# A change to a kernel

A Trainium2 kernel in raw Bass. Each change is traced through the code before it is run; then its result is given, and at the end why.

## The inputs

From the reference program:

~~~python
kernel_name = 'mk_xattn_ffn_d1_seqx_r2_1de055'
~~~

The reference program's inputs, by name, type and shape:

~~~text
x: float32 [2, 1024, 2048]
pos_BxS: int32 [2, 1024]
ctx_1024: float32 [2, 2048, 512]
L0_xattn_attn_read_w: float32 [512, 3, 4]
L0_xattn_attn_read_g: float32 [1536]
L0_xattn_attn_read_b: float32 [1536]
L0_xattn_qkv_w: float32 [3, 512, 512]
L0_xattn_attn_wod_w: float32 [520, 512]
L0_xattn_attn_wab_w: float32 [112, 512]
L0_xattn_attn_wab_b: float32 [112]
L0_xattn_attn_du_w: float32 [512, 8]
L0_xattn_attn_du_b: float32 [512]
L0_xattn_mlp_read_w: float32 [512, 2, 4]
L0_xattn_mlp_read_g: float32 [1024]
L0_xattn_mlp_read_b: float32 [1024]
L0_xattn_mlp_wod_w: float32 [520, 2048]
L0_xattn_mlp_wab_w: float32 [112, 2048]
L0_xattn_mlp_wab_b: float32 [112]
L0_xattn_mlp_du_w: float32 [512, 8]
L0_xattn_mlp_du_b: float32 [512]
L0_ffn_weight_q: int32 [2048, 2048]
L0_ffn_scale: float32 [2048, 32]
L0_ffn_zp: float32 [2048, 32]
L0_ffn_bias: float32 [2048]
~~~

## The kernel

This version passes the check below. Parts that the changes do not touch are left out, as marked.

~~~python
import math
from contextlib import ExitStack
import numpy as np
import concourse.bass as bass
from concourse import mybir
F32 = mybir.dt.float32
F32R = mybir.dt.float32r
I32 = mybir.dt.int32
BF16 = mybir.dt.bfloat16
ALU = mybir.AluOpType
ACT = mybir.ActivationFunctionType
AX = mybir.AxisListType.X
ds = bass.ds
P = 128
# ... lines 15 to 19 left out
DR = 8
NH, HD = 16, 32
M = 2048
NA = (C - 1) * RH
NAB = NA + C * RH
NW = H + DR + NAB
G = 64
EPS = 1e-5
TILES = T // P
KD, KH, KM = D // P, H // P, M // P
# ... lines 30 to 38 left out
        self.reg, self.off, self.tiles = reg, off, tiles
# ... lines 40 to 51 left out
def steps(eng, tiles, depth, unroll, body, peel=0, start=0, after=None):
    head = -(-max(depth, peel) // unroll) * unroll
    turns = (tiles - head) // unroll
    for s in range(start, head):
        body(Step(None, s, tiles), s % unroll, lambda d, s=s: 0 <= s - d < tiles)
    if turns:
        with eng.Fori(0, turns) as i:
            base = i * unroll
            for j in range(unroll):
                body(Step(base, head + j, tiles), j, lambda d: True)
    for s in range(head + turns * unroll, tiles + depth):
        body(Step(None, s, tiles), s % unroll, lambda d, s=s: 0 <= s - d < tiles)
        if after is not None and s >= tiles:
            after(s - tiles)
# ... lines 66 to 81 left out
    def sem(name):
        handle = nc.alloc_semaphore(name=tag + name)
        TAKEN.append(handle)
        return handle
    return sb, ps, sem
def shelf(nc, tag, start, end):
    at = start
    def put(name, shape, dt=F32):
        nonlocal at
        handle = nc.alloc_sbuf_tensor_at(tag + name, shape, dt, offset=at)
        at += -(-4 * math.prod(shape[1:]) // 32) * 32
        assert at <= end, (tag, name, at, end)
        return handle
    return put
# ... lines 96 to 98 left out
def spread(ap, *dims):
    return ap.broadcast_to(list(dims))
def build_constants(nc, ctx, io):
    sb, ps, sem = allocators(nc, ctx, "c_")
    k = {}
    k["ident"] = sb("ident", [P, P])
# ... lines 105 to 107 left out
    k["settled"] = sem("settled")
    with ExitStack() as c:
        sb2, _, sem = allocators(nc, c, "c_")
# ... lines 111 to 135 left out
def build_qkv(nc, io, k, zone):
    HD2 = HD // 2
    with ExitStack() as ctx:
        _, _, sem = allocators(nc, ctx, "s1_")
        O = 3
        OW = O * HD
        sb = shelf(nc, "s1_", zone["keep"], zone["tables"])
        wh = sb("q_wh", [P, KH, O * H], F32R)
        brow = sb("q_brow", [P, O * H], F32R)
        spf = sb("q_spf", [P, KD, OW])
        sb = shelf(nc, "s1_", zone["tables"] + 4 * zone["slot"], zone["end"])
        wl = sb("q_wl", [P, KH, O * H], F32R)
        wsum = sb("q_wsum", [P, KD * OW])
        c64 = sb("q_c64", [P, P], F32R)
# ... lines 150 to 152 left out
        more = sb
# ... lines 154 to 159 left out
        rw = sb("q_rw", [P, KD, O])
        m32 = sb("q_m32", [P, HD])
# ... lines 162 to 168 left out
        w_in, small_in, blk, dve_w, act_w, pe_w, d = (sem(n) for n in
# ... lines 170 to 231 left out
        def low_weights(dve):
            for o in range(O):
                for kt in range(KH):
                    cols = slice(o * H, (o + 1) * H)
                    dve.wait_ge(act_w, o * KH + kt + 1)
                    dve.scalar_tensor_tensor(wl[:, kt, cols], wraw[:, kt, cols], gam[:, o, kt:kt + 1],
                                             wh[:, kt, cols], ALU.mult, ALU.subtract).then_inc(wl_ok, 1)
            dve.wait_ge(pe_w, 3)
            dve.tensor_copy(brow[:], psQ[:].rearrange("p o n -> p (o n)")).then_inc(brow_ok, 1)
            dve.wait_ge(brow_ok, 1)
            dve.tensor_tensor(brow[64:P, :], psQ[64:P].rearrange("p o n -> p (o n)"), brow[64:P, :],
                              ALU.subtract).then_inc(brow_ok, 1)
        def high_weights(act):
            act.wait_ge(small_in, 64)
# ... lines 246 to 250 left out
            act.wait_ge(w_in, 16)
# ... lines 252 to 266 left out
        def bias_rows(pe):
            pe.wait_ge(dve_w, 2)
            pe.wait_ge(w_in, 16)
# ... lines 270 to 276 left out
        sb = shelf(nc, "s1_", zone["tables"], zone["tables"] + 4 * zone["slot"])
        xt = sb("q_xt", [P, 2, KD, P])
        xc = sb("q_xc", [P, 2, D])
        hs = more("q_hs", [P, D])
        sh = more("q_sh", [P, 2])
        yr = more("q_yr", [P, KD, OW])
        yn = more("q_yn", [P, O, H])
        yth = more("q_yth", [P, O, KH, P], F32R)
        ytl = more("q_ytl", [P, O, KH, P], F32R)
        bst = more("q_bst", [P, 4, 6])
        bsy = more("q_bsy", [P, O, 6])
        mv = more("q_mv", [P, O, 2])
# ... lines 289 to 299 stand in the diff
        Y_LESS, Y_AGG, Y_VAR, Y_INV, Y_SQ = 2, 8, 9, 10, 11
        x_in = [sem(f"x_in{p}") for p in range(2)]
# ... lines 302 to 315 left out
        def sync(sp, after):
            def body(s, p, live):
                if live(2):
                    sp.wait_ge(hs_ok, count(s - 2, 1, 1))
                    sp.sem_inc(k["settled"], 1)
                    sp.dma_start(io["hsD"][ds((s - 2).at(P), P), :], hs[:]).then_inc(hs_out, 16)
                if live(0):
                    if (s - 2).exists():
                        sp.wait_ge(y_mm, count(s - 2, 4, 4))
                    sp.sem_inc(k["settled"], 1)
                    tok = s.at(P)
                    sp.dma_start(xt[:, p], io["xT"][:, :, ds(tok, P)]).then_inc(x_in[p], 16)
                    sp.dma_start(xc[:, p], io["xP"][ds(tok, P), :]).then_inc(x_in[p], 16)
                    if at_slot(s, 0):
                        sp.dma_start(wraw[:], io["wqkv"]).then_inc(w_in, 16)
                if live(4):
                    sp.wait_ge(qt_hi, count(s - 4, 2, 2))
                    sp.sem_inc(k["settled"], 1)
                    sp.wait_ge(qt_lo, count(s - 4, 2, 2))
                    sp.sem_inc(k["settled"], 1)
                    b_, kt_ = place(s - 4)
                    for side in range(2):
                        for hl, buf in ((0, qth), (1, qtl)):
                            dst = io["qkT"][side, hl].rearrange("(g p) t -> p g t", p=P)
                            dst = dst[:, ds(b_ * KH, KH), ds(kt_ * P, P)]
                            sp.dma_start(dst, buf[:, side].bitcast(F32)).then_inc(qk_out, 16)
            load_small(sp)
            steps(sp, TILES, 4, 2, body, after=after)
# ... lines 344 to 352 left out
        def scalar(act):
            def hi_y(s, o):
# ... lines 355 to 357 left out
                act.activation(yth[:, o], y_bank[o][:], ACT.Copy).then_inc(yt_hi, 1)
# ... lines 359 to 404 left out
        def tensor(pe):
# ... lines 406 to 465 left out
            def body(s, p, live):
# ... lines 467 to 488 left out
                if live(2):
# ... lines 490 to 496 stand in the diff
            def lo_qk(s, r):
                dve.wait_ge(qt_hi, count(s - 3, 2, r + 1))
                dve.tensor_tensor(qtl[:, r], qk_bank[r][:], qth[:, r], ALU.subtract).then_inc(qt_lo, 1)
            def less_mean(s, half):
# ... lines 501 to 505 left out
                dve.scalar_tensor_tensor(yr[:, tiles].rearrange("p (b t) n -> p b (t n)", b=2),
                                         wsum[:].rearrange("p (h b n) -> p h b n", h=2, b=2)[:, half],
                                         sx[:, 1 - p_of(s), 1:2], psY[:, :, 0:4 * OW], ALU.mult, ALU.add)\
# ... lines 509 to 511 left out
            def x_statistics(s, p):
# ... lines 513 to 516 left out
                dve.sem_inc(k["settled"], 1)
                dve.bn_aggr(sx[:, p, 3:5], bst[:]).then_inc(x_norm, 1)
                dve.wait_ge(x_norm, count(s, 8, X_AGG))
                dve.tensor_scalar(sx[:, p, 0:1], sx[:, p, 4:5], EPS, None, ALU.add).then_inc(x_norm, 1)
                dve.tensor_scalar(sx[:, p, 1:2], sx[:, p, 3:4], -1.0, None, ALU.mult).then_inc(x_norm, 1)
                dve.wait_ge(x_norm, count(s, 8, X_EPS))
                dve.reciprocal(sx[:, p, 2:3], sx[:, p, 0:1]).then_inc(x_norm, 1)
            def body(s, p, live):
# ... lines 525 to 538 left out
                if live(1):
# ... lines 540 to 543 left out
                    dve.sem_inc(k["settled"], 1)
# ... lines 545 to 547 left out
                    dve.tensor_scalar(sy[:, 0], mv[:, :, 1], sx[:, 1 - p, 2:3], EPS, ALU.mult, ALU.add).then_inc(y_norm, 1)
# ... lines 549 to 551 left out
                    dve.tensor_scalar(sy[:, 1], sy[:, 4], sx[:, 1 - p, 2:3], None, ALU.mult).then_inc(y_norm, 1)
# ... lines 553 to 555 left out
                if live(2):
# ... lines 557 to 562 left out
                    dve.tensor_tensor(ra[:].rearrange("p (n j) -> p n j", j=HD2), src,
                                      spread(cos.unsqueeze(1), P, 2 * 2 * NH, HD2), ALU.mult).then_inc(rot_ab, 1)
                    swapped = psQ[:, 0:2].rearrange("p s (n x j) -> p (s n) x j", x=2, j=HD2)[:, :, ::-1, :]
                    dve.tensor_tensor(rb[:].rearrange("p (n x j) -> p n x j", x=2, j=HD2), swapped,
                                      spread(sin.rearrange("p (x j) -> p x j", x=2).unsqueeze(1),
                                             P, 2 * NH, 2, HD2), ALU.mult).then_inc(rot_ab, 1)
                if live(3):
# ... lines 570 to 576 stand in the diff
            sp.wait_ge(x_norm, 8 * TILES)
        def stored(sp, tiles):
# ... lines 579 to 581 left out
        def projected(eng):
# ... lines 583 to 589 left out
        def added(eng, tiles):
            eng.wait_ge(rot, tiles)
        def values_made(act):
            act.wait_ge(v_ok, TILES)
        return dict(sync=sync, tensor=tensor, scalar=scalar, gpsimd=gpsimd, vector=vector, rows_read=rows_read, stored=stored,
                    state_stored=state_stored, projected=projected, reads_out=reads_out, banks_out=banks_out,
                    values_made=values_made, added=added)
def build_attention(nc, io, k, zone, qkv):
    with ExitStack() as ctx:
        _, _, sem = allocators(nc, ctx, "s2_")
# ... lines 600 to 636 left out
        av_mm, o_ok = sem("av_mm"), sem("o_ok")
        o_out = [sem(f"o_out{i}") for i in range(2)]
        LAST = 4
        def load(sp, s, p):
            if (s - 4).exists():
                sp.wait_ge(x_mm, count(s - 4, PK, PK))
            sp.sem_inc(k["settled"], 1)
            at = ds(s.at(HD), HD)
            for dst, parts in ((qa, ((0, 0), (0, 0), (0, 1))), (ka, ((1, 0), (1, 1), (1, 0)))):
                for j, (side, hl) in enumerate(parts):
                    sp.dma_start(dst[j * HD:(j + 1) * HD, p, :].bitcast(F32),
                                 io["qkT"][side, hl, at, :]).then_inc(in_[p], 16)
        def sync_ahead(sp, i):
            if i == 1:
                qkv["rows_read"](sp)
# ... lines 652 to 660 stand in the diff
                    qkv["state_stored"](sp)
                if live(0):
                    load(sp, s, p)
                if live(2):
                    sp.wait_ge(mt_lo, count(s - 2, 1, 1))
                    sp.sem_inc(k["settled"], 1)
                    slot = (s.off - 2) % RING
                    for hl in range(2):
                        sp.dma_start(qa[K3 + hl:K3 + hl + 1, slot, :].bitcast(F32).rearrange("o (q j) -> o q j", j=P),
                                     mt[hl][:]).then_inc(m_in, 16)
                if live(5):
                    sp.wait_ge(o_ok, count(s - 5, 2, 2))
                    sp.sem_inc(k["settled"], 1)
                    r, at = (p + 1) % 2, ds((s - 5).at(HD), HD)
                    for half in range(2):
# ... lines 676 to 683 stand in the diff
                sp.wait_ge(o_out[r], 16 * 3 * heads // 2)
        def tensor(pe):
            def scores(s, p, g):
# ... lines 687 to 691 left out
                for qi, off in rows[g]:
                    at, kk = off, 0
# ... lines 694 to 706 left out
            def turn_max(s, slot):
                pe.wait_ge(mx_ok, count(s - 1, QT, QT))
                pe.transpose(psX[slot % 2][0:QT, 512:512 + P], mx[:, (slot - 1) % 2], k["ident"][:]).then_inc(mt_mm, 1)
# ... lines 710 to 729 left out
            def values(s, r, g):
# ... lines 731 to 734 left out
                for half, ki in blocks[g]:
                    if half == 0:
                        pe.wait_ge(pl_ok, count(s - 3, PK - 1, ki + 1))
                    if ki == 0 and (s - 4).exists():
                        pe.wait_ge(o_ok, count(s - 4, 2, half + 1))
# ... lines 740 to 749 left out
            def body(s, slot, live):
                if s.reg is None and s.off == 1:
                    qkv["banks_out"](pe)
                for i in range(SG):
# ... lines 754 to 757 left out
                    if live(2):
                        scoresT(s, (slot - 2) % RING, i)
# ... lines 760 to 766 stand in the diff
                    dve.wait_ge(mt_mm, count(s - 2, 1, 1))
                for qi, off in rows[g]:
                    dve.tensor_reduce(mx[:, slot % 2, qi:qi + 1], psS[:, off:off + (qi + 1) * P], AX, ALU.max).then_inc(mx_ok, 1)
            def evacuate(s, r, half):
# ... lines 771 to 773 left out
                dve.tensor_copy(ot[:, r, half * 512:(half + 1) * 512], psO[0:VW, half, :]).then_inc(o_ok, 1)
            def remainder(s, slot):
                dve.wait_ge(exp_ok, count(s - 2, 2 * PK, 2))
                if (s - 4).exists():
                    dve.wait_ge(av_mm, count(s - 4, 2, 2))
# ... lines 779 to 786 stand in the diff
                    evacuate(s - 4, slot % 2, 1)
                if live(0):
                    maxima(s, slot, 1)
                if live(1):
# ... lines 791 to 793 left out
                    dve.scalar_tensor_tensor(mt[1][:].bitcast(F32R), psX[slot % 2][0:QT, 512:512 + P], -1.0, mt[0][:],
                                             ALU.mult, ALU.subtract).then_inc(mt_lo, 1)
# ... lines 796 to 800 left out
                if live(3):
                    evacuate(s - 3, (slot - 3) % 2, 0)
# ... lines 803 to 809 stand in the diff
                if j == 0 and (s - 4).exists():
                    act.wait_ge(av_mm, count(s - 4, 2, 2))
                src = psX[(slot + j) % 2][:, 0:wide[j]]
                at = base[packs[j][0]]
                if j and (s - 3).exists():
                    act.wait_ge(pl_ok, count(s - 3, PK - 1, j))
                full = pf[:, j - 1, 0:wide[j]] if j else src
                scale = float(1 / np.sqrt(np.float32(HD)))
                act.activation(ph[:, r, at:at + wide[j]], src, ACT.Exp, scale=scale).then_inc(exp_ok, 1)
                if j == 0:
# ... lines 820 to 827 stand in the diff
                    if j == 0 and live(1):
                        act.wait_ge(mt_mm, count(s - 1, 1, 1))
                        if (s - 2).exists():
                            act.wait_ge(m_in, dma_count(s - 2, 1, 2))
                        act.activation(mt[0][:].bitcast(F32R), psX[slot % 2][0:QT, 512:512 + P], ACT.Copy, scale=-1.0)\
                           .then_inc(mt_hi, 1)
                    if j == 0 and live(2):
                        v = k["v_flat"][:, ds((s - 2).at(QT * HD), QT * HD)].rearrange("p (t d) -> p t d", d=HD)
                        act.activation(vs[:, slot % 2, :, 0:HD], v, ACT.Copy).then_inc(vh_ok, 1)
            steps(act, HEADS, LAST, RING, body, LAST + 2)
        def gpsimd_ahead(pool, i):
            if i == 0:
                qkv["rows_read"](pool)
                qkv["added"](pool, TILES - 1)
                pool.memset(ka[K3:KM_, :, :].bitcast(F32), 1.0).then_inc(ones_ok, 1)
                pool.wait_ge(ones_ok, 1)
# ... lines 844 to 850 stand in the diff
                r = slot % 2
                pool.wait_ge(vh_ok, count(s - 2, 1, 1))
                v = k["v_flat"][:, ds((s - 2).at(QT * HD), QT * HD)].rearrange("p (t d) -> p t d", d=HD)
                pool.tensor_tensor(vs[:, r, :, HD:2 * HD], v, vs[:, r, :, 0:HD], ALU.subtract).then_inc(vl_ok, 1)
                for j in range(1, PK):
# ... lines 856 to 859 left out
                    pool.tensor_tensor(pl[:, r, cols], pf[:, j - 1], ph[:, r, cols], ALU.subtract).then_inc(pl_ok, 1)
            steps(pool, HEADS, LAST, RING, body, LAST + 2)
# ... lines 862 to 871 left out
        def outputs_out(pe):
# ... lines 873 to 879 stand in the diff
    A0, O0 = S0, S0 + NA
    B0 = O0 + H
    K0 = B0 + NA
    with ExitStack() as ctx:
        _, _, sem = allocators(nc, ctx, "s3_")
        sb = shelf(nc, "s3_", zone["keep"], zone["tables"])
        wh = sb("w_wh", [P, KH, NW], F32R)
        wl = sb("w_wl", [P, KH, NW], F32R)
        brow = sb("w_brow", [P, NW], F32R)
        c64 = sb("w_c64", [P, P], F32R)
        du = sb("w_du", [S0, H])
        spf = sb("w_spf", [P, KD * 2 * HD + HD])
        pick = sb("w_pick", [NH, KH, P])
        pa = sb("w_pa", [P, 2, 1 + NW])
        one_c = sb("w_one", [P, 1])
        eps_c = sb("w_eps", [P, 1])
        gam = sb("w_gam", [P, 2 * KH])
        bet = sb("w_bet", [P, 2 * KH])
        sb = shelf(nc, "s3_", zone["tables"], zone["XB"])
# ... lines 899 to 901 left out
        sb = shelf(nc, "s3_", zone["S"], zone["S"] + 4 * zone["slot"] // 2)
        ypart = sb("w_yp", [P, 2, 2, KH * P])
        rr = sb("w_rr", [NH, B, L])
        sb = shelf(nc, "s3_", zone["small"] + zone["slot"] // 4 * 3, zone["keep"])
        sums = sb("w_sums", [P, B, HEADS // B * L // P])
# ... lines 907 to 913 stand in the diff
        ab = sb("w_ab", [P, C - 1, H])
        sb = shelf(nc, "s3_", zone["E"], zone["end"])
# ... lines 916 to 926 left out
        psA, psB, psD, psX, psT0, psT1, psR = banks(
            nc, "s3_", ("w_psA", [P, 512]), ("w_psB", [P, 512]), ("w_psD", [P, 512]), ("w_psX", [P, 512]),
# ... lines 929 to 986 stand in the diff
            return io[name][b * HEADS // B:(b + 1) * HEADS // B].rearrange(folded, j=width)
        def load_sums(sp, b):
            att["stored"](sp, (b + 1) * HEADS // B)
# ... lines 990 to 996 left out
        def load_inverse(sp, b):
            sp.wait_ge(rec_out, 16 * (b + 1))
            sp.dma_start(rr[:, b], io["oR"][b * NH:(b + 1) * NH]).then_inc(rr_in, 16)
        o_in = [sem(f"o_in{p}") for p in range(2)]
        o_ok, o_mm, o_norm, y_hi, y_lo = sem("o_ok"), sem("o_mm"), sem("o_norm"), sem("y_hi"), sem("y_lo")
# ... lines 1002 to 1027 left out
        def load_outputs(sp, s, p):
            if (s - 2).exists():
                sp.wait_ge(o_ok, count(s - 2, 1, 1))
            sp.sem_inc(k["settled"], 1)
# ... lines 1032 to 1036 left out
        def load_state(sp, s, q):
            if (s - 3).exists():
                sp.wait_ge(t_ok, count(s - 3, C, C))
            sp.sem_inc(k["settled"], 1)
            if (s - 3).exists():
                sp.wait_ge(res_ok, count(s - 3, C, SKIP))
            sp.sem_inc(k["settled"], 1)
            sp.dma_start(hin[:, q], io["hsD"][ds((s - 1).at(P), P), :]).then_inc(h_in[q], 16)
        def sync_ahead(sp, i):
# ... lines 1046 to 1056 left out
        def vector_ahead(dve, i):
            if i == 1:
                invert_sums(dve, 0)
        def sync(sp, after):
            def body(s, p, live):
                q = 1 - p
                if s.reg is None and s.off == 2:
                    load_sums(sp, 1)
                if s.reg is None and s.off == 3:
                    store_inverse(sp, 1)
                if s.reg is None and s.off == 4:
                    load_inverse(sp, 1)
                if live(0):
                    load_outputs(sp, s, p)
                if live(1):
                    load_state(sp, s, q)
                if live(3):
                    sp.wait_ge(res_ok, count(s - 3, C, C))
                    sp.sem_inc(k["settled"], 1)
                    sp.dma_start(io["hs2"][ds((s - 3).at(P), P), :], res[:, q]).then_inc(st_out[q], 16)
                if live(5):
                    sp.wait_ge(g_ev, count(s - 5, 2, 2))
                    sp.sem_inc(k["settled"], 1)
                    sp.dma_start(io["giT"][ds((s - 5).at(), 1)].rearrange("o p f -> (o p) f"),
                                 gT[:, q].rearrange("p o f -> p (o f)")).then_inc(t_out[q], 16)
            steps(sp, TILES, LAST + 1, 2, body, LAST + 2, start=2, after=after)
            for out in st_out + t_out:
                sp.wait_ge(out, 16 * TILES // 2)
        def tensor(pe, after):
# ... lines 1086 to 1119 left out
            def spread_sums(s):
# ... lines 1121 to 1125 left out
                mm.then_inc(o_mm, 1)
            def turn_small(s, q, live):
# ... lines 1128 to 1132 left out
                pe.transpose(psL, pa[:, q, 0:S0], k["ident"][:]).then_inc(dl_mm, 1)
# ... lines 1134 to 1149 left out
            def read(s):
# ... lines 1151 to 1153 left out
                for half in range(2):
                    for i in reversed(range(8)):
                        kt = 8 * half + i
                        lead = HD if i else 0
                        mm = pe.matmul(psR[:, half, i * 2 * HD - lead:(i + 1) * 2 * HD], hT[:, kt],
                                       spf[:, HD + kt * 2 * HD - lead:HD + (kt + 1) * 2 * HD],
# ... lines 1160 to 1167 stand in the diff
                if s.reg is None and s.off == 3:
                    att["outputs_out"](pe)
                if s.reg is None and s.off == 5:
# ... lines 1171 to 1193 left out
        def scalar(act, after):
# ... lines 1195 to 1211 left out
            def take(s, q, side):
# ... lines 1213 to 1216 left out
                if side == 0:
                    act.activation(pa[:, q, 1:1 + PA], psA[:, 0:PA], ACT.Copy).then_inc(pa_ok, 1)
                else:
                    act.activation(pa[:, q, 1 + PA:], psB[:, 0:PB], ACT.Copy).then_inc(pa_ok, 1)
            def softplus_small(s, q):
# ... lines 1222 to 1224 left out
                act.activation(sp_[:, H:], pa[:, q, A0:O0], ACT.Abs).then_inc(low_e, 1)
# ... lines 1226 to 1304 left out
                pool.sem_inc(k["settled"], 1)
# ... lines 1306 to 1314 left out
                pool.sem_inc(k["settled"], 1)
# ... lines 1316 to 1349 left out
        def vector(dve):
# ... lines 1351 to 1361 left out
                dve.sem_inc(k["settled"], 1)
# ... lines 1363 to 1370 left out
                    dve.sem_inc(k["settled"], 1)
                    dve.tensor_scalar(yn[:, o].rearrange("p (b t j) -> p b t j", b=2, j=HD), view[:, :, :, o],
                                      nmv[:, o, 0:1], nsc[:, 1, o:o + 1], ALU.subtract, ALU.mult).then_inc(yn_ok, 1)
            def update(s, p, c):
# ... lines 1375 to 1377 left out
                dve.tensor_tensor(bank[:], bank[:], t[:, c], ALU.mult).then_inc(prod_ok, 1)
# ... lines 1379 to 1386 left out
            def deltas(s):
# ... lines 1388 to 1394 left out
                dve.tensor_tensor(slots(ab[:]), spread(delta.unsqueeze(1), P, C - 1, HS, RH),
                                  rows16(gate[:, 0], C - 1), ALU.mult).then_inc(ab_ok, 1)
            def skip(s, q):
                dve.wait_ge(ab_ok, count(s - 1, 1, 1))
                dve.wait_ge(t_ok, count(s - 1, C, SKIP))
                dve.tensor_tensor(psD[:], psD[:], t[:, C - 1], ALU.mult).then_inc(prod_ok, 1)
# ... lines 1401 to 1408 left out
            def body(s, p, live):
# ... lines 1410 to 1418 left out
                if live(0):
                    dve.wait_ge(o_mm, count(s, 1, 1))
                    dve.wait_ge(o_ok, count(s, 1, 1))
                    dve.tensor_tensor(psA[:], psA[:], yraw[:], ALU.mult).then_inc(o_norm, 1)
# ... lines 1423 to 1426 left out
                if live(0):
                    dve.wait_ge(y_hi, count(s, 1, 1))
                    dve.tensor_tensor(yl[:].rearrange("p t j -> p (t j)"), psA[:], yh[:].rearrange("p t j -> p (t j)"),
                                      ALU.subtract).then_inc(y_lo, 1)
# ... lines 1431 to 1433 left out
                if s.reg is None and s.off == 2:
# ... lines 1435 to 1441 stand in the diff
    S0 = DR + 1
    PA, PB = DR + NA + HW, HW + NA + RH
# ... lines 1444 to 1446 left out
    with ExitStack() as ctx:
        _, _, sem = allocators(nc, ctx, "s5_")
        sb = shelf(nc, "s5_", zone["XA"], zone["end"])
        brow = sb("w_brow", [P, NW], F32R)
        c64 = sb("w_c64", [P, P], F32R)
        du = sb("w_du", [S0, H])
        braw = sb("w_braw", [P, NW])
        wl = sb("w_wl", [P, KM, NW], F32R)
        wh = sb("w_wh", [P, KM, NW], F32R)
        one_c = sb("w_one", [P, 1])
        eps_c = sb("w_eps", [P, 1])
# ... lines 1458 to 1463 left out
        pa = sb("w_pa", [P, 2, 1 + NW])
# ... lines 1465 to 1476 left out
        PT, RW = 2, 3
        sb = shelf(nc, "s5_", zone["S"], zone["S"] + 2 * zone["slot"])
        wraw = sb("w_raw", [P, RW, PT, NW])
# ... lines 1480 to 1484 left out
        w_in = [sem(f"w_in{i}") for i in range(RW)]
        small_in, w_hi, w_lo, prep, one_ok = (sem(n) for n in ("small_in", "w_hi", "w_lo", "prep", "one_ok"))
# ... lines 1487 to 1510 left out
        def sync_ahead(sp, i):
# ... lines 1512 to 1528 left out
        def vector_ahead(dve, i):
# ... lines 1530 to 1543 left out
            part = slice(i * PT, (i + 1) * PT)
# ... lines 1545 to 1550 left out
            sp.sem_inc(k["settled"], 1)
            sp.dma_start(yraw[:].rearrange("p t j -> p (t j)"),
                         io["mlpT"][ds(s.at(), 1)].rearrange("o p f -> (o p) f")).then_inc(y_in, 16)
        def sync(sp, after):
            sp.wait_ge(mlp["mm_u"], CHUNKS * KM)
            sp.wait_ge(mlp["mo_ok"], CHUNKS * KM)
            def body(s, p, live):
                if live(2):
                    if (s - 4).exists():
                        sp.wait_ge(sub_ok, count(s - 4, 2, 2))
                    sp.sem_inc(k["settled"], 1)
                    sp.dma_start(hin[:, p], io["hs2"][ds((s - 2).at(P), P), :]).then_inc(h_in[p], 16)
                if live(0):
                    load_y(sp, s)
                if live(4):
                    sp.wait_ge(res_ok, count(s - 4, 1, 1))
                    sp.sem_inc(k["settled"], 1)
                if live(3):
                    sp.dma_start(xin[:], io["xP"][ds((s - 3).at(P), P), :]).then_inc(xin_in, 16)
                if live(4):
                    sp.dma_start(io["x3"][ds((s - 4).at(P), P), :], res[:, p]).then_inc(st_out[p], 16)
                if live(5):
                    sp.wait_ge(t_ev, count(s - 5, 4, 4))
                    sp.sem_inc(k["settled"], 1)
                    sp.dma_start(io["xnT"][ds((s - 5).at(), 1)].rearrange("o p f -> (o p) f"),
                                 hT[:].rearrange("p t j -> p (t j)")).then_inc(t_out, 16)
            steps(sp, TILES, LAST + 1, 2, body, LAST + 2, start=1, after=after)
# ... lines 1578 to 1655 left out
        def hi_y(act, s, p, half):
            part = slice(half * KM // 2, (half + 1) * KM // 2)
# ... lines 1658 to 1733 left out
        def gpsimd(pool, after):
            def lo_y(s, p, half):
                part = slice(half * KM // 2, (half + 1) * KM // 2)
# ... lines 1737 to 1742 left out
                pool.sem_inc(k["settled"], 1)
# ... lines 1744 to 1750 left out
                pool.sem_inc(k["settled"], 1)
# ... lines 1752 to 1804 left out
                dve.sem_inc(k["settled"], 1)
# ... lines 1806 to 1833 left out
def build_mlp(nc, io, k, zone, w1, plane):
    UNITS = CHUNKS * KM
    with ExitStack() as ctx:
        _, _, sem = allocators(nc, ctx, "s4_")
        sb = shelf(nc, "s4_", zone["S"], zone["W"])
        raw = sb("m_raw", [P, 2, 2 * KH, P])
        wraw = sb("m_wraw", [P, 2, 2 * KH, P])
# ... lines 1841 to 1853 left out
        w_in = [sem(f"w_in{p}") for p in range(2)]
        w_hi, w_lo = sem("w_hi"), sem("w_lo")
# ... lines 1856 to 1858 left out
        ahead = {UNITS - 8: (0,), UNITS - 7: (1,), UNITS - 6: (2, 3), UNITS - 5: (4,), UNITS - 4: (5,), UNITS - 3: (6, 7)}
# ... lines 1860 to 1899 left out
        def sync_ahead(sp, i):
# ... lines 1901 to 1959 left out
        def sync(sp, load_w2, load_y):
            for u in range(UNITS):
                if u + 4 < KS:
                    load_weights(sp, u + 4)
                if u < UNITS - KS and 1 <= u % KS <= CH:
                    load_reads(sp, CH * (u // KS + 1) + u % KS - 1)
                if 0 <= u - (CHUNKS - 1) * KS + 1 < KS:
                    load_weights(sp, KS + u - (CHUNKS - 1) * KS + 1)
                if u in made:
                    plane["load"](sp, made.index(u))
                if u - 6 in made:
                    plane["store"](sp, made.index(u - 6))
                for i in ahead.get(u + 1, ()):
                    load_w2(sp, i)
                if u == UNITS - 3:
                    load_y(sp)
                half, chunk, m = parts(u)
                sp.wait_ge(mo_ok, u + 1)
                dst = io["mlpT"].rearrange("t p f -> p t f")[:, CH * chunk:CH * (chunk + 1), ds((KS * half + m) * P, P)]
                sp.dma_start(dst, mo[:, u % 2].rearrange("p (t j) -> p t j", j=P)).then_inc(mo_out[u % 2], 16)
            for p in range(2):
                sp.wait_ge(mo_out[p], 16 * UNITS // 2)
# ... lines 1982 to 1984 left out
        def scalar(act, hi_w2, hi_y):
            for u in range(UNITS):
                if u:
                    gate(act, u)
                if u + 3 < KS:
                    hi_w(act, u + 3)
                if u < UNITS - KS and 1 <= u % KS <= CH:
                    hi_x(act, CH * (u // KS + 1) + u % KS - 1)
                if 1 <= u - (CHUNKS - 1) * KS < KS:
                    hi_w(act, KS + u - 1 - (CHUNKS - 1) * KS)
                if u == CHUNKS * KS:
                    hi_w(act, KM - 1)
                for i in ahead.get(u, ()):
                    hi_w2(act, i)
                if u == UNITS - 2:
                    hi_y(act, 0)
                    hi_y(act, 1)
        def vector(dve, lo_w2):
            lo_w(dve, 2)
            for u in range(UNITS):
                dve.wait_ge(sil_ok, u + 1)
                dve.wait_ge(mm_u, u + 1)
                if u >= 2:
                    dve.wait_ge(mo_out[u % 2], 16 * (u // 2))
                dve.tensor_tensor(mo[:, u % 2], psU[u % 2][:], sil[:, u % 2], ALU.mult).then_inc(mo_ok, 1)
                if u + 3 < KS:
                    lo_w(dve, u + 3)
                if u < UNITS - KS and 1 <= u % KS <= CH:
                    lo_x(dve, CH * (u // KS + 1) + u % KS - 1)
                if 1 <= u - (CHUNKS - 1) * KS < KS:
                    lo_w(dve, KS + u - 1 - (CHUNKS - 1) * KS)
                if u == CHUNKS * KS:
                    lo_w(dve, KM - 1)
                if u - 3 in made:
                    plane["less_zero"](dve, made.index(u - 3))
                if u - 4 in made:
                    plane["times_scale"](dve, made.index(u - 4))
                for i in ahead.get(u, ()):
                    lo_w2(dve, i)
# ... lines 2024 to 2028 left out
        _, _, sem = allocators(nc, ctx, "s7_")
# ... lines 2030 to 2060 left out
def build_ffn(nc, io, k, zone, w2):
    UNITS = C * TILES
# ... lines 2063 to 2065 left out
    with ExitStack() as ctx:
        _, _, sem = allocators(nc, ctx, "s6_")
        slot = zone["slot"]
# ... lines 2069 to 2093 left out
        less_ok, w_ok, w_hi, w_lo = sem("less_ok"), sem("w_ok"), sem("w_hi"), sem("w_lo")
# ... lines 2095 to 2131 left out
        def sync_ahead(sp, i):
# ... lines 2133 to 2154 left out
        def sync(sp):
            w2["drained"](sp)
            for u in range(3, UNITS):
                c, tile = u // TILES, u % TILES
                if FROM <= tile < FROM + PAIRS and c + 1 < C:
                    for v in range(2):
                        load_piece(sp, (c + 1) * KD + 2 * (tile - FROM) + v)
                serve(sp, u)
            for p in range(2):
                sp.wait_ge(y_out[p], 16 * UNITS // 2)
# ... lines 2165 to 2172 left out
        def hi_first(act, i):
            act.wait_ge(first_in[i], 16)
            part = slice(2 * i, 2 * i + 2)
            act.activation(wh0[:, part], wl0[:, part].bitcast(F32), ACT.Copy).then_inc(first_hi, 1)
        def lo_first(dve, i):
            part = slice(2 * i, 2 * i + 2)
# ... lines 2179 to 2215 left out
        def scalar(act):
            for u in range(3, UNITS):
                if u + 2 < UNITS:
                    hi_x(act, u + 2)
                for v in made_in(u):
                    hi_piece(act, v)
# ... lines 2222 to 2225 left out
        def vector_ahead(dve, i):
# ... lines 2227 to 2237 left out
        def vector(dve):
            for u in range(3, UNITS):
                for v in made_in(u):
                    less_zero(dve, v)
                finish(dve, u)
                if u + 2 < UNITS:
                    lo_x(dve, u + 2)
                for v in made_in(u):
                    lo_piece(dve, v)
# ... lines 2247 to 2260 left out
        def unit(pe, u):
# ... lines 2262 to 2267 left out
            if c and tile == 0:
                pe.wait_ge(w_lo, c * KD)
# ... lines 2270 to 2286 left out
        return dict(sync=sync, tensor=tensor, scalar=scalar, gpsimd=gpsimd, vector=vector, sync_ahead=sync_ahead,
                    tensor_ahead=tensor_ahead, scalar_ahead=scalar_ahead, vector_ahead=vector_ahead, gpsimd_ahead=gpsimd_ahead,
                    tensor_amid=tensor_amid, scalar_amid=scalar_amid, vector_amid=vector_amid)
def build_rest(nc, io, k, zone):
    held = len(TAKEN)
# ... lines 2292 to 2298 stand in the diff
    for handle in spent:
        nc.release_semaphore(handle)
    held = len(TAKEN)
    w2 = build_write2(nc, io, k, zone, mlp, plane, cleared)
    ffn = build_ffn(nc, io, k, zone, w2)
    renewed = TAKEN[held:]
# ... lines 2305 to 2312 stand in the diff
            ffn["sync"](sp)
        @block.tensor
        def _(pe):
            qkv["tensor"](pe)
            att["tensor"](pe)
            w1["tensor"](pe, lambda i: mlp["tensor_ahead"](pe, i))
            mlp["tensor"](pe)
            w2["tensor"](pe, lambda i: ffn["tensor_ahead"](pe, i), lambda: ffn["tensor_amid"](pe))
# ... lines 2321 to 2332 stand in the diff
            ffn["scalar"](act)
# ... lines 2334 to 2339 stand in the diff
            for handle in renewed:
                pool.sem_clear(handle)
            pool.sem_inc(cleared, 1)
            w2["gpsimd"](pool, lambda i: ffn["gpsimd_ahead"](pool, i))
# ... lines 2344 to 2351 stand in the diff
            ffn["vector"](dve)
def lay_out(nc):
    base = -(-nc.sbuf_base // 32) * 32
    slot, half = 8 * 1024, 32 * 1024
    zone = {"slot": slot, "half": half, "S": base, "W": base + 3 * slot}
# ... lines 2357 to 2359 left out
    zone["end"] = nc.sbuf_top // 32 * 32
# ... lines 2361 to 2370 left out
        io[name] = nc.dram_tensor(name, shape, F32).ap()
# ... lines 2372 to 2374 left out
        zone = lay_out(nc)
        allocate_values(nc, k, zone["S"])
        build_rest(nc, io, k, zone)
def kernel(x, pos_BxS, ctx_1024, L0_xattn_attn_read_w, L0_xattn_attn_read_g, L0_xattn_attn_read_b, L0_xattn_qkv_w,
# ... lines 2379 to 2394 left out
    a = {n: np.asarray(v) for n, v in dict(
        x=x, pos=pos_BxS, win=ctx_1024, arw=L0_xattn_attn_read_w, arg=L0_xattn_attn_read_g, arb=L0_xattn_attn_read_b,
        qkv=L0_xattn_qkv_w, awod=L0_xattn_attn_wod_w, awab=L0_xattn_attn_wab_w, awabb=L0_xattn_attn_wab_b,
# ... lines 2398 to 2427 left out
    io = {n: nc.dram_tensor(n, v.shape, mybir.dt.from_np(v.dtype), kind="ExternalInput").ap() for n, v in arrays.items()}
# ... lines 2429 to 2432 left out
~~~

## The check

Each version is built for the chip and then run in the instruction-level simulator with its race detector on. The run must end, and the outputs must be finite and agree with the reference within bounds. A version can fail by a data race, a semaphore race, a deadlock, NaN or inf, wrong values, a read of memory that it has not written, or a refusal by the build. The simulator fills memory that was never written with NaN and refuses most reads of bytes that still belong to an earlier tile.

## Change 1, to the kernel above

~~~diff
--- before.py
+++ after.py
@@ -289,11 +289,11 @@
         sx = more("q_sx", [P, 2, 5])
         sy = more("q_sy", [P, 5, O])
         more = shelf(nc, "s1_", zone["raw"], zone["stage"])
+        qth = more("q_qth", [P, 2, KH, P], F32R)
+        qtl = more("q_qtl", [P, 2, KH, P], F32R)
         ra = more("q_ra", [P, 2 * H])
         rb = more("q_rb", [P, 2 * H])
         qk = more("q_qk", [P, 2 * H])
-        qth = more("q_qth", [P, 2, KH, P], F32R)
-        qtl = more("q_qtl", [P, 2, KH, P], F32R)
         sb = shelf(nc, "s1_", zone["raw"], zone["end"])
         wraw = sb("q_wraw", [P, KH, O * H])
         X_AGG, X_EPS, X_NEG, X_INV = 5, 6, 7, 8
@@ -490,7 +490,7 @@
                     project(s, 2)
             weight_sums(pe)
             steps(pe, TILES, 3, 2, body)
-        def vector(dve):
+        def vector(dve, after):
             def lo_y(s, o):
                 dve.wait_ge(yt_hi, count(s - 2, 3, o + 1))
                 dve.tensor_tensor(ytl[:, o], y_bank[o][:], yth[:, o], ALU.subtract).then_inc(yt_lo, 1)
@@ -570,7 +570,7 @@
                     lo_qk(s, 0)
                     lo_qk(s, 1)
             angles(dve)
-            steps(dve, TILES, 3, 2, body)
+            steps(dve, TILES, 3, 2, body, after=after)
         def rows_read(sp):
             sp.wait_ge(y_mm, 4 * TILES)
             sp.wait_ge(hs_ok, TILES)
@@ -652,9 +652,7 @@
                 qkv["stored"](sp, TILES - 2)
                 load(sp, Step(None, 0, HEADS), 0)
                 load(sp, Step(None, 1, HEADS), 1)
-            if i == 3:
-                qkv["projected"](sp)
-        def sync(sp, late, after):
+        def sync(sp, after):
             def body(s, p, live):
                 if s.reg is None and s.off == RING:
                     qkv["stored"](sp, TILES)
@@ -676,8 +674,6 @@
                         sp.dma_start(io["oT"][half, at, :], ot[half * HD:(half + 1) * HD, r, :])\
                           .then_inc(o_out[r], 16)
                     sp.dma_start(io["oS"][ds((s - 5).at(), 1), :], ot[2 * HD:VW, r, :]).then_inc(o_out[r], 16)
-                if s.reg is None:
-                    late(s.off)
             steps(sp, HEADS, LAST + 1, RING, body, LAST + 2, start=2, after=after)
         def stored(sp, heads):
             for r in range(2):
@@ -760,7 +756,7 @@
                     if i == 0 and live(1):
                         turn_max(s, slot)
             steps(pe, HEADS, LAST, RING, body, LAST + 2)
-        def vector(dve, early, after):
+        def vector(dve, after):
             def maxima(s, slot, g):
                 dve.wait_ge(s_mm, count(s, SG, g + 1))
                 if g == 0 and (s - 2).exists():
@@ -779,8 +775,6 @@
                 dve.tensor_tensor(pl[:, slot % 2, 0:512], psX[slot % 2][:, 0:512], ph[:, slot % 2, 0:512], ALU.subtract)\
                    .then_inc(pl4_ok, 1)
             def body(s, slot, live):
-                if s.reg is None:
-                    early(s.off)
                 if live(0):
                     maxima(s, slot, 0)
                 if live(4):
@@ -803,7 +797,7 @@
                 if live(0):
                     maxima(s, slot, 4)
             steps(dve, HEADS, LAST, RING, body, LAST + 2, after=after)
-        def scalar(act, early):
+        def scalar(act):
             def exps(s, slot, j):
                 r = slot % 2
                 act.wait_ge(x_mm, count(s - 2, PK, j + 1))
@@ -820,8 +814,8 @@
                     act.wait_ge(exp_ok, count(s - 2, 2 * PK, 1))
                 act.activation(full, src, ACT.Exp, scale=scale).then_inc(exp_ok, 1)
             def body(s, slot, live):
-                if s.reg is None:
-                    early(s.off)
+                if s.reg is None and s.off == 2:
+                    qkv["values_made"](act)
                 for j in range(PK):
                     if live(2):
                         exps(s, (slot - 2) % RING, j)
@@ -844,7 +838,6 @@
                 pool.memset(vs[:, :, :, 2 * HD:VW].bitcast(F32), 1.0).then_inc(ones_ok, 1)
                 pool.wait_ge(ones_ok, 2)
         def gpsimd(pool):
-            qkv["added"](pool, TILES)
             def body(s, slot, live):
                 if not live(2):
                     return
@@ -873,7 +866,7 @@
             pe.wait_ge(o_ok, 2 * HEADS)
         return dict(sync_ahead=sync_ahead, sync=sync, tensor=tensor, scalar=scalar, gpsimd_ahead=gpsimd_ahead, gpsimd=gpsimd, vector=vector, stored=stored, values_read=values_read,
                     tables_read=tables_read, scores_out=scores_out, outputs_out=outputs_out)
-def build_write1(nc, io, k, zone, att):
+def build_write1(nc, io, k, zone, qkv, att):
     HW = H // 2
     S0 = DR + 1
     PA, PB = DR + NA + HW, HW + NA + RH
@@ -907,7 +900,9 @@
         rw = sb("w_rw", [P, KD, 2])
         m32 = sb("w_m32", [P, HD])
         flat64 = sb("w_flat", [P, P])
-        wraw = shelf(nc, "s3_", zone["stage"], zone["end"])("w_raw", [P, NW])
+        wraw0 = shelf(nc, "s3_", zone["raw"] + 20 * 1024, zone["end"])("w_raw0", [P, 2, NW])
+        wraw1 = shelf(nc, "s3_", zone["raw"] + 8 * 1024, zone["end"])("w_raw1", [P, 2, NW])
+        braw = shelf(nc, "s3_", zone["raw"] + 14 * 1024, zone["end"])("w_braw", [P, NW])
         sb = shelf(nc, "s3_", zone["XB"], zone["XA"])
         hin = sb("w_hin", [P, 2, D])
         t = sb("w_t", [P, C, H])
@@ -929,58 +924,55 @@
             ("w_psT0", [P, 512]), ("w_psT1", [P, 512]), ("w_psR", [P, 2, 512]))
         psT = [psT0, psT1]
         psL = psT[1][0:S0, 0:P]
-        w_in = sem("w_in")
+        w_in = [sem(f"w_in{i}") for i in range(2)]
         rw_in, small_in = sem("rw_in"), sem("small_in")
         sums_in, rec_ok, rec_out, rr_in = sem("sums_in"), sem("rec_ok"), sem("rec_out"), sem("rr_in")
         w_hi, prep, w_lo, ready = sem("w_hi"), sem("prep"), sem("w_lo"), sem("ready")
-        AT = 2
-        def prepare_sync(sp, slot):
-            i = slot - AT
+        def prepare_sync(sp, i):
             if i == 0:
+                sp.dma_start(wraw0[:], io["wo1"][:, 0:2]).then_inc(w_in[0], 16)
+            if i == 2:
+                qkv["projected"](sp)
+                qkv["added"](sp, TILES)
+                sp.sem_inc(k["settled"], 1)
+                sp.dma_start(wraw1[:], io["wo1"][:, 2:4]).then_inc(w_in[1], 16)
                 sp.dma_start(rw[:], io["wr2"]).then_inc(rw_in, 16)
+                sp.dma_start(braw[:], io["bsm1"]).then_inc(small_in, 16)
                 sp.dma_start(du[:], io["du1"]).then_inc(small_in, 16)
                 sp.dma_start(gam[:], io["g2"]).then_inc(small_in, 16)
                 sp.dma_start(bet[:], io["b2"]).then_inc(small_in, 16)
-            if 0 <= i <= KH:
-                if i:
-                    sp.wait_ge(w_lo, i)
-                sp.dma_start(wraw[:], io["wo1"][:, i] if i < KH else io["bsm1"]).then_inc(w_in, 16)
-        def prepare_scalar(act, slot):
-            i = slot - AT - 1
-            if 0 <= i < KH:
-                act.wait_ge(w_in, 16 * (i + 1))
-                act.activation(wh[:, i], wraw[:], ACT.Copy).then_inc(w_hi, 1)
-        def constants(dve):
-            dve.memset(one_c[:], 1.0).then_inc(ready, 1)
-            dve.memset(eps_c[:], EPS).then_inc(ready, 1)
-            dve.memset(pa[:, :, 0:1], 1.0).then_inc(ready, 1)
-            dve.memset(spf[:, 0:HD], 0.0).then_inc(ready, 1)
+        def prepare_scalar(act):
+            act.wait_ge(prep, 2)
+            act.activation(c64[:], flat64[:], ACT.Copy).then_inc(ready, 1)
+            act.activation(pick[:].rearrange("h g (n d) -> h (g n) d", d=HD),
+                           spread(k["ident"][0:NH, 0:NH].unsqueeze(2), NH, NH, HD), ACT.Copy).then_inc(ready, 1)
+            for part, raw in enumerate((wraw0, wraw1)):
+                act.wait_ge(w_in[part], 16)
+                act.activation(wh[:, 2 * part:2 * part + 2], raw[:], ACT.Copy).then_inc(w_hi, 1)
+            act.wait_ge(small_in, 64)
+            act.activation(brow[:], braw[:], ACT.Copy).then_inc(w_hi, 1)
+        def prepare_vector(dve):
             dve.memset(flat64[:], 1.0 / 64).then_inc(prep, 1)
-            dve.tensor_copy(pick[:].rearrange("h g (n d) -> h (g n) d", d=HD),
-                            spread(k["ident"][0:NH, 0:NH].unsqueeze(2), NH, NH, HD)).then_inc(ready, 1)
             dve.tensor_reduce(m32[:], k["ident"][:].rearrange("p (c j) -> p j c", c=C), AX, ALU.max)\
                .then_inc(prep, 1)
-            dve.wait_ge(prep, 2)
-            dve.tensor_copy(c64[:], flat64[:]).then_inc(ready, 1)
-        def prepare_vector(dve, slot):
-            i = slot - AT - 1
-            if i == 0:
-                constants(dve)
-            if i == 1:
-                dve.wait_ge(rw_in, 16)
-                dve.wait_ge(prep, 2)
-                dve.tensor_tensor(spf[:, HD:].rearrange("p (t j) -> p t j", j=HD),
-                                  spread(rw[:].rearrange("p t o -> p (t o)").unsqueeze(2), P, KD * 2, HD),
-                                  spread(m32[:].unsqueeze(1), P, KD * 2, HD), ALU.mult).then_inc(prep, 1)
-            if 0 <= i < KH:
-                dve.wait_ge(w_hi, i + 1)
-                dve.tensor_tensor(wl[:, i], wraw[:], wh[:, i], ALU.subtract).then_inc(w_lo, 1)
-            if i == KH:
-                dve.wait_ge(w_in, 16 * (KH + 1))
-                dve.wait_ge(small_in, 48)
-                dve.tensor_copy(brow[:], wraw[:]).then_inc(prep, 1)
-                dve.wait_ge(prep, 4)
-                dve.tensor_tensor(brow[64:P, :], wraw[64:P, :], brow[64:P, :], ALU.subtract).then_inc(ready, 1)
+        def prepare_gpsimd(pool):
+            qkv["projected"](pool)
+            pool.memset(one_c[:], 1.0).then_inc(ready, 1)
+            pool.memset(eps_c[:], EPS).then_inc(ready, 1)
+            pool.memset(pa[:, :, 0:1], 1.0).then_inc(ready, 1)
+            pool.memset(spf[:, 0:HD], 0.0).then_inc(ready, 1)
+            pool.wait_ge(prep, 2)
+            pool.sem_inc(k["settled"], 1)
+            pool.wait_ge(rw_in, 16)
+            pool.tensor_tensor(spf[:, HD:].rearrange("p (t j) -> p t j", j=HD),
+                               spread(rw[:].rearrange("p t o -> p (t o)").unsqueeze(2), P, KD * 2, HD),
+                               spread(m32[:].unsqueeze(1), P, KD * 2, HD), ALU.mult).then_inc(ready, 1)
+            for part, raw in enumerate((wraw0, wraw1)):
+                pool.wait_ge(w_hi, part + 1)
+                pool.tensor_tensor(wl[:, 2 * part:2 * part + 2], raw[:], wh[:, 2 * part:2 * part + 2], ALU.subtract)\
+                    .then_inc(w_lo, 1)
+            pool.wait_ge(w_hi, 3)
+            pool.tensor_tensor(brow[64:P, :], braw[64:P, :], brow[64:P, :], ALU.subtract).then_inc(ready, 1)
         folded = "n (q j) -> (n q) j"
         width = HEADS // B * L // P
         def half_of(name, b):
@@ -1160,8 +1152,8 @@
                                        start=True, stop=True)
                 mm.then_inc(r_mm, 1)
             att["scores_out"](pe)
-            pe.wait_ge(w_lo, KH)
-            pe.wait_ge(ready, 7)
+            pe.wait_ge(w_lo, 2)
+            pe.wait_ge(ready, 8)
             pe.wait_ge(rr_in, 16)
             def body(s, p, live):
                 q = 1 - p
@@ -1435,7 +1427,7 @@
                     invert_sums(dve, 1)
             steps(dve, TILES, LAST, 2, body, LAST + 2)
         return dict(sync_ahead=sync_ahead, vector_ahead=vector_ahead, prepare_sync=prepare_sync, prepare_scalar=prepare_scalar,
-                    prepare_vector=prepare_vector, sync=sync, tensor=tensor, scalar=scalar, gpsimd=gpsimd, vector=vector, o_ok=o_ok, o_mm=o_mm,
+                    prepare_vector=prepare_vector, prepare_gpsimd=prepare_gpsimd, sync=sync, tensor=tensor, scalar=scalar, gpsimd=gpsimd, vector=vector, o_ok=o_ok, o_mm=o_mm,
                     r_mm=r_mm, g_mm=g_mm, g_ok=g_ok, t_ok=t_ok, res_ok=res_ok, t_ev=t_ev, t_out=t_out)
 def build_write2(nc, io, k, zone, mlp, stored, cleared):
     HW = H // 2
@@ -2292,7 +2284,7 @@
     qkv = build_qkv(nc, io, k, zone)
     att = build_attention(nc, io, k, zone, qkv)
     spent = TAKEN[held:]
-    w1 = build_write1(nc, io, k, zone, att)
+    w1 = build_write1(nc, io, k, zone, qkv, att)
     plane = build_plane(nc, io, k, zone)
     mlp = build_mlp(nc, io, k, zone, w1, plane)
     cleared = nc.alloc_semaphore(name="cleared")
@@ -2305,8 +2297,11 @@
     with nc.Block() as block:
         @block.sync
         def _(sp):
-            qkv["sync"](sp, lambda i: att["sync_ahead"](sp, i))
-            att["sync"](sp, lambda slot: w1["prepare_sync"](sp, slot), lambda i: w1["sync_ahead"](sp, i))
+            def ahead(i):
+                w1["prepare_sync"](sp, i)
+                att["sync_ahead"](sp, i)
+            qkv["sync"](sp, ahead)
+            att["sync"](sp, lambda i: w1["sync_ahead"](sp, i))
             w1["sync"](sp, lambda i: mlp["sync_ahead"](sp, i))
             mlp["sync"](sp, w2["sync_ahead"], w2["load_y"])
             w2["sync"](sp, lambda i: ffn["sync_ahead"](sp, i))
@@ -2321,12 +2316,9 @@
             ffn["tensor"](pe)
         @block.scalar
         def _(act):
-            def early(slot):
-                if slot == 2:
-                    qkv["values_made"](act)
-                w1["prepare_scalar"](act, slot)
             qkv["scalar"](act)
-            att["scalar"](act, early)
+            w1["prepare_scalar"](act)
+            att["scalar"](act)
             w1["scalar"](act, lambda i: mlp["scalar_ahead"](act, i))
             mlp["scalar"](act, w2["scalar_ahead"], w2["hi_y"])
             w2["scalar"](act, lambda i: ffn["scalar_ahead"](act, i), lambda: ffn["scalar_amid"](act))
@@ -2334,6 +2326,8 @@
         @block.gpsimd
         def _(pool):
             qkv["gpsimd"](pool, lambda i: att["gpsimd_ahead"](pool, i))
+            qkv["added"](pool, TILES)
+            w1["prepare_gpsimd"](pool)
             att["gpsimd"](pool)
             w1["gpsimd"](pool, lambda i: mlp["gpsimd_ahead"](pool, i))
             pool.wait_ge(mlp["mm_u"], KS)
@@ -2344,8 +2338,11 @@
             ffn["gpsimd"](pool)
         @block.vector
         def _(dve):
-            qkv["vector"](dve)
-            att["vector"](dve, lambda slot: w1["prepare_vector"](dve, slot), lambda i: w1["vector_ahead"](dve, i))
+            def ahead(i):
+                if i == 1:
+                    w1["prepare_vector"](dve)
+            qkv["vector"](dve, ahead)
+            att["vector"](dve, lambda i: w1["vector_ahead"](dve, i))
             w1["vector"](dve)
             mlp["vector"](dve, w2["vector_ahead"])
             w2["vector"](dve, lambda i: ffn["vector_ahead"](dve, i), lambda: ffn["vector_amid"](dve))
~~~

### Trace

1. Hunks in order.
- qkv shelf `raw`: `qth`, `qtl` move ahead of `ra`, `rb`, `qk`.
- `qkv["vector"]` gains `after`, passed to `steps`.
- `att` sync: `projected` at i == 3 and the `late` hook go.
- `att` vector and scalar lose `early`; scalar keeps `values_made` at offset 2. `att` gpsimd loses `added(pool, TILES)`.
- `build_write1` takes `qkv`. `w_raw` becomes `wraw0` (raw+20K), `wraw1` (raw+8K) and `braw` (raw+14K).
- `w_in` becomes two semaphores. Preparation is split over sync, scalar, vector and gpsimd, with new counts on `small_in`, `w_hi`, `w_lo`, `prep` and `ready`.
- PE waits become `w_lo` 2 and `ready` 8.
- Block wiring: `ahead` hooks on sync and vector, `prepare_scalar` and `prepare_gpsimd` between stages 1 and 2.

2. Sizes. `NH, HD = 16, 32` with `pick` viewed as 16 groups of 32 over `KH` gives H = 512, KH = 4. `k["ident"]`, viewed as `c=C` by HD over 128 for the reduction into `m32`, gives C = 4. `rows16` suggests RH = 16, so NW = 512 + 8 + 48 + 64 = 632, or 2528 bytes. `qth` and `qtl` are 2·4·128·4 = 4096 bytes each, and `ra`, `rb`, `qk` are 4096 each. New map from `raw`: qth 0..4096, qtl ..8192, ra ..12288, rb ..16384, qk ..20480. The total is the same 20480, so the assertion against `stage` holds as before.

3. Does the reorder hurt `q_wraw`, which covers 4·1536·4 = 24576 bytes from `raw`? Its readers are the ACT high weights, `low_weights` on DVE and the bias work on PE. `ra` is written only from `psQ`, and `qth` only after transposes of rotated results, both of which need the split weights. Shifting offsets inside 0..20480 leaves that dependence in place. Closed.

4. New raw buffers. `wraw0` is 20480..25536, clear of all five. `wraw1` is 8192..13248, over `ra` and the head of `rb`. `braw` is 14336..16864, over the tail of `rb` and the first 480 bytes of `qk`. `qth` and `qtl`, still being stored for the last tile, are untouched.

5. When are they written? Sync depth is 4, so `after` runs with i = 0..3 at s = TILES..TILES+3. At i = 0 only `wraw0` is loaded. At i = 2 come `projected`, `added(sp, TILES)`, then `wraw1` and `braw`. `added` is `eng.wait_ge(rot, tiles)`: the last sum of `ra` and `rb` has completed, so both sources are free. That closes `wraw1`.

6. `braw` needs more: `qk` of the last tile is read by the PE transposes into `qk_bank`. `rot` says that `qk` was written, not that it was read. At i = 2 the sync body has only waited `qt_hi` and `qt_lo` for tile TILES-2. The last tile's transposes are therefore covered only if `projected` covers them, and its body is among lines 583 to 589, left out. This stays an open risk; the printed lines prove neither side.

7. `wraw0` at i = 0: the part below raw+24576 was `q_wraw`, whose reads precede the conversions already awaited. Beyond it, the tail reaches raw+25536. The old `w_raw` began at `stage`, which is at or above raw+20480, and lived during attention. Stage-1 use of those bytes and attention's shelf are left out.

8. ACT writes `wh[:, 0:2]` after `w_in[0]`, whose DMA was issued before `projected`. Does this hit the stage-1 `wh` at `keep` while PE reads it? `prepare_scalar` follows `qkv["scalar"]`, whose last `qt_hi` conversion needs the last tile's transposes. `project(s, 2)` stands in PE's body at live(2), one step before the tile's qk turn. The Trainium skill's TensorE page states that matmuls start and complete in program order, so the transpose's semaphore implies the projections are done. `c64` lies at 22752..23264 from `keep`, also inside the old `wh`, and closes the same way.

9. `du`, `gam`, `bet` come by DMA after `projected` on sync. `one_c`, `eps_c`, `pa` and `spf` are written by Pool after its own `projected`. `wl` from Pool comes after the same wait. DVE's early `flat64` and `m32` sit past `small + 6K`, below `keep`, away from the printed stage-1 shelves. Only the omitted allocations could clash.

10. Counts.
- `prep`: two DVE increments. ACT waits 2 and Pool waits 2.
- `small_in`: braw, du, gam, bet make 64, and ACT waits 64, the full total.
- `w_in[0]` and `w_in[1]`: 16 each, waited 16.
- `w_hi`: 1, 2, then 3 with `brow`.
- `w_lo`: 2, PE waits 2.
- `ready`: ACT 2 (`c64`, `pick`), Pool 4 memsets, `spf` and `brow`, 8 in all. PE waits 8, the total, so mixed order between ACT and Pool cannot satisfy it early.

11. Producer coverage for PE: `wh` is read by Pool before `w_lo`, so `w_lo` 2 implies both ACT writes. The upper `brow` is the last Pool write, made after `w_hi` 3, so `ready` 8 implies the lower half too. `spf[:, HD:]` was under `prep` 3 and is now under `ready`. Closed by `ready` 8.

12. Pool ordering. The GPSIMD page warns that consecutive Pool instructions do not order the Q7 cores. Here `spf` reads `rw` and `m32` from DMA and DVE, each guarded by `rw_in` or `prep`. `wl` reads ACT output guarded by `w_hi`. `brow[64:P]` reads what ACT wrote. No Pool instruction reads an earlier Pool output, and none touches PSUM. In and out of `brow` use the same addresses elementwise, with no shift.

13. Shapes and engines. `wh[:, 2*part:2*part+2]` is [P, 2, NW], like `raw[:]`. `io["wo1"][:, 0:2]` matches, since it was indexed `[:, i]` before. `pick` on ACT is a copy [16, 16, 32] from a broadcast, legal as an SBUF read pattern. The page on ScalarE names a plain copy among its work.

14. Deadlock? DVE reaches i == 1 at s = TILES+1 with no wait inside `prepare_vector`. Sync at i = 2 waits projections and `rot` TILES. PE, DVE and Pool need from sync at that time only the stores through tile TILES-2, issued in that body before the hook. Sync then goes on to the last store. ACT waits on `w_in[1]` and `small_in`, both issued at i = 2. Pool waits `w_hi` from ACT, none of whose waits in `prepare_scalar` is on a Pool increment. No cycle.

15. Removed waits. `projected` at i == 3 moved to i == 2, earlier on the same queue. `added(pool, TILES)` moved just before `prepare_gpsimd`. `values_made` stays at offset 2 for ACT. The `wraw` recycling wait on `w_lo` goes with the single buffer.

16. Weighing: counts, order and legality close. The riskiest new access is `braw` over the first 480 bytes of `qk`, which rests on `projected` just before it; if that covers only the projections, the outcome is a data race with the last transpose. Nothing printed establishes that fault, and the layout keeps the still-live `qth` and `qtl` apart deliberately by bytes. The forecast is a pass, with a data race as the main alternative.

Verdict before the run: it passes the check (chance of passing: 60 in 100).

### Result

The version failed with a data race.

~~~text
RaceCondition: Single-core race (core 0)
WRITE(s3_w_braw_157) without proper synchronization with prior op READ(s1_q_qk_122) which is PE instruction #1221, but this WRITE is only synchronized with PE instructions through #1220. The current op is SDMA packets on HWDGE queue of SP (qSPDynamicHW) engines 0,1,2,3,4,5,6,7,8,9,10,11,12,13,14,15 (#128 on engine 0).
Prior Instruction I-2846 :  PE Matmult wait:S[s1_qt_lo]>=29 out=[dt.float32@s1_psC_set:[[512, 128], [1, 128]]] in=[dt.float32@c_ident_set:[[128, 128], [1, 128]], dt.float32@s1_q_qk_122_set:[[1024, 128], [1, 128]]] start_tensor_calc=True stop_tensor_calc=True is_transpose=True tile_size=(128, 128) tile_position=(0, 0) 
Current Instruction I-469 :  SP DMACopy out=[dt.float32@s3_w_braw_157_set:[[632, 128], [1, 632]]] in=[dt.float32@bsm1_set:[[632, 128], [1, 632]]] queue=qSPDynamicHW mode=Copy oob_is_err=True cce_op=AluOpType.bypass single_packet=False ant_dge_precooked=True  update:S[s3_small_in]+=16
  F
~~~

## Trying a fix

Step 6 found it: the SP write of `s3_w_braw_157` lacks order after PE #1221, a transpose reading `s1_q_qk_122`; the waits reach only #1220. At i == 3 the body has awaited the last tile's `qt_hi` and `qt_lo`, so the loads belong there.

~~~diff
--- before.py
+++ after.py
@@ -932,5 +932,5 @@
             if i == 0:
                 sp.dma_start(wraw0[:], io["wo1"][:, 0:2]).then_inc(w_in[0], 16)
-            if i == 2:
+            if i == 3:
                 qkv["projected"](sp)
                 qkv["added"](sp, TILES)
~~~

At s = TILES + 3 `live(4)` waits for both `qt_hi` increments of the last tile, which likely follow every transpose of `qk`; the hook runs after that. Sync depth 4 reaches i = 3. The last conversions need only stores already issued, and ACT and Pool reach their preparation waits after stage 1, so no cycle appears. Counts and layout stay as they were. The remaining risk is a later overlap with attention or write1 in omitted allocations. Chance of passing: 80 in 100.

The patched version failed with a data race.

~~~text
RaceCondition: Serialization hazard (Pool instruction with Q7 core 4 reading SBUF partitions 64-79 then Pool instruction with Q7 core 0 reading SBUF partitions 64-79): the earlier instruction is Pool instruction #40 and engine Pool is only synchronized with Pool instructions through #33 when the current instruction issues; two Q7 cores both reading, or both writing, the same 16 SBUF partitions at the same time can corrupt data and hang the Pool engine (seen on trn2 hardware). Make the Pool engine wait for the earlier instruction's completion before it issues the current one.
Earlier instruction:
I-13294 :  PL TensorTensor wait:S[s3_w_hi]>=2 out=[dt.float32r@s3_w_wl_135_set+1264:[[2528, 128], [1, 1264]]] in=[dt.float32@s3_w_raw1_156_set:[[1264, 128], [1, 1264]], dt.float32r@s3_w_wh_134_set+1264:[[2528, 128], [1, 1264]]] op=AluOpType.subtract  update:S[s3_w_lo]++1
Current instruction:
[cut]
~~~

### A second try, on top of the first

The first fault is gone; a hazard it hid now shows. Pool #40 is the second `wl` subtraction, from `s3_w_raw1_156`, waiting `w_hi` 2. Its operands start at partition 0, so Q7 core 4 serves 64-79. The current instruction's line is cut; the next Pool instruction is the `brow[64:P]` subtraction that change 1 put there. Cores count from its start partition, so core 0 serves 64-79. `pool.wait_ge(w_hi, 3)` follows ACT, not Pool, leaving Pool known only through #33, before seven printed instructions. `w_lo` 2 must precede `brow`. The same slip follows: attention's first Pool subtraction likely starts at partition 0, and `vh_ok` does not cover `brow`. `ready` 8, whose last increment is `brow`'s, must precede it. Both waits keep the work on Pool.

~~~diff
--- before.py
+++ after.py
@@ -973,5 +973,7 @@
                     .then_inc(w_lo, 1)
             pool.wait_ge(w_hi, 3)
+            pool.wait_ge(w_lo, 2)
             pool.tensor_tensor(brow[64:P, :], braw[64:P, :], brow[64:P, :], ALU.subtract).then_inc(ready, 1)
+            pool.wait_ge(ready, 8)
         folded = "n (q j) -> (n q) j"
         width = HEADS // B * L // P
~~~

`w_lo` 2 counts both `wl` subtractions, and each core runs its share in order, so the earlier memsets are covered too. `ready` 8 needs two ACT and six Pool increments; ACT makes its two before any `w_hi`, and the five earlier Pool ones precede `brow`, so neither wait can deadlock. Counts stay unchanged. The remaining risk is a later fault hidden so far, in attention's omitted shelves or in write1. Chance of passing: 82 in 100.

The patched version passed the check.

The pass confirms both orderings together. The patch cures both faults, though its two Pool waits were not tested apart, no message reported the pair that `ready` 8 orders, and it was not run on a chip. It gives up the earlier issue of the whole `i == 2` block: `wraw1`, `rw`, `du`, `gam` and `bet` now also wait a step that `braw` needed. That `qt_hi` follows the transposes was inferred past left-out lines, and that the cut instruction is the `brow` subtraction was inferred from the printed order. Attention's printed Pool subtractions, such as the one into `vs[:, r, :, HD:2 * HD]`, take the tensors from their first row; only the allocations of those tensors are left out.

## Why change 1 failed

The deciding rule is that a write needs an ordering after the last read of the same bytes. The Trainium skill's overview says that engines are parallel and synchronize only through semaphores. The increments of `rot` are on left-out lines; by its use it tells that `ra` and `rb` were consumed and `qk` written, and the message shows that waiting for it does not cover the read of `qk`. Before the change `wo1` and `bsm1` went through `w_raw` at `zone["stage"]`, past the end of `qk`.

A chip would be exposed too: a DMA landing early puts bias values into the transposed `qk` columns.

The second rule is that two Pool instructions which give the same 16 partitions to different Q7 cores, and both read or both write there, need a completion wait or an explicit drain between them. The GPSIMD page says that consecutive Pool instructions are no barrier between cores. Before the change the half-range `brow` subtraction ran on DVE, so this preparation put no such pair on Pool.

The trace in hindsight. Step 4 had the right bytes and step 6 the right reader, but step 6 ended "the printed lines prove neither side", and step 16 turned that into a pass, leaning on a layout that "keeps the still-live `qth` and `qtl` apart deliberately".

Step 8 held the missing fact: `project(s, 2)` stands at live(2), "one step before the tile's qk turn". A wait for projections therefore says nothing about the transposes that follow on PE, which should have moved the forecast towards a race. The body of `projected` is left out; the message shows that the waits did not reach the transpose.

The sizes in steps 2 and 4 recount correctly.

Step 12 named the GPSIMD warning but tested only whether a Pool instruction reads an earlier Pool output. It wrote down `brow[64:P]` without asking which core serves partition 64 there and which core serves it in the `wl` subtraction before. So step 16's statement that order closes was false for Pool as well.

To carry over. When a prefetch buffer is laid over a previous stage's buffers, add up its end in bytes and, for every buffer it touches, name a wait that follows the last reads and writes of the shared bytes; a semaphore that says a buffer was written does not free it. When work moves to Pool, also compare the start partitions of Pool instructions that have no completion wait or explicit drain between them: where a different start hands the same partitions to another core, and both instructions read or both write there, or the later reads what the earlier wrote, a completion wait or an explicit drain is needed.
